# A change to a kernel

A Trainium2 kernel in Tile for eight cores. Each change is traced through the code before it is run; then its result is given, and at the end why.

## The reference

~~~python
import numpy as np
import jax
import jax.numpy as jnp
def _softmax(x, axis=-1):
    return jax.nn.softmax(x, axis=axis)
def _gelu(x):
    return jax.nn.gelu(x, approximate=True)
def _silu(x):
    return jax.nn.silu(x)
def _sigmoid(x):
    return jax.nn.sigmoid(x)
def _layernorm(x, axis=-1, eps=1e-5):
    m = jnp.mean(x, axis=axis, keepdims=True)
    v = jnp.var(x, axis=axis, keepdims=True)
    return (x - m) / jnp.sqrt(v + eps)
def _scatter_add(tgt, idx, src, axis=0):
    return tgt.at[idx].add(src)
def _segment_sum(src, seg, n):
    return jax.ops.segment_sum(src, seg, n)
kernel_name = 'mk_rec_standalone_d1_rec_724ae1'
def setup_float32(seed: int = 0):
    np.random.seed(seed)
    _w = jnp.asarray
    def _rec_inputs():
        import jax
        import jax.numpy as jnp
        _rk = jax.random.key(0)
        r_feature_emb = 7.22013e-05 + 1.00017 * jax.random.normal(jax.random.fold_in(_rk, 1), (4096, 32, 64), jnp.float32)
        return r_feature_emb
    r_feature_emb = _rec_inputs()
    def _L0_rec_setup():
        import jax, jax.numpy as jnp
        import numpy as np
        from itertools import combinations
        NUM_FIELDS = 32
        EMBED = 64
        PAIRS = np.array(list(combinations(range(NUM_FIELDS), 2)), dtype=np.int32)
        key = jax.random.key(0)
        k1, k2 = jax.random.split(key)
        feature_emb = jax.random.normal(k1, (4096, NUM_FIELDS, EMBED), dtype=jnp.float32)
        W = jax.random.normal(k2, (PAIRS.shape[0], EMBED, EMBED), dtype=jnp.float32) * (1.0 / np.sqrt(EMBED))
        return {'feature_emb': feature_emb, 'W': W}
    _L0_rec_all = _L0_rec_setup()
    _L0_rec_in = {k: v for k, v in _L0_rec_all.items() if k in ('W', )}
    del _L0_rec_all
    return {
        "r_feature_emb": r_feature_emb,
        "L0_rec_W": _L0_rec_in["W"],
    }
def reference_float32(r_feature_emb, L0_rec_W):
    import jax
    import jax.numpy as jnp
    def _L0_rec_ref(feature_emb, W):
        import jax, jax.numpy as jnp
        import numpy as np
        from itertools import combinations
        NUM_FIELDS = 32
        EMBED = 64
        PAIRS = np.array(list(combinations(range(NUM_FIELDS), 2)), dtype=np.int32)
        idx_i = jnp.asarray(PAIRS[:, 0])
        idx_j = jnp.asarray(PAIRS[:, 1])
        v_i = feature_emb[:, idx_i, :]
        v_j = feature_emb[:, idx_j, :]
        proj = jnp.einsum('bpe,pfe->bpf', v_i, W)
        return proj * v_j
    y = _L0_rec_ref(r_feature_emb, L0_rec_W)
    return y
_drawn_inputs = setup_float32
def setup_float32(seed=0):
    import zlib
    import numpy as np
    out = dict(_drawn_inputs(seed))
    spreads = {}
    factors = {}
    for name, (base, spread) in spreads.items():
        noise = np.random.default_rng([zlib.crc32(name.encode()), seed]).standard_normal(out[name].shape)
        drawn = base * np.exp(spread * noise) if base else spread * noise
        out[name] = jnp.asarray(drawn.astype(out[name].dtype))
    for name, factor in factors.items():
        out[name] = (out[name] * factor).astype(out[name].dtype)
    return out
def setup_inputs():
    return {k: jnp.asarray(v).astype(jnp.bfloat16) for k, v in setup_float32(0).items()}
def reference(**inputs):
    out = reference_float32(**{k: v.astype(jnp.float32) for k, v in inputs.items()})
    return jax.tree.map(lambda v: v.astype(jnp.bfloat16), out)
~~~

## The kernel

This version passes the check below.

~~~python
from contextlib import ExitStack
from concourse import bass, mybir
from concourse.libnrt import PhysicalAddress, get_dma_mask_from_physical, logical_to_physical_core_id
from concourse.masks import make_identity
NF = 32
E = 64
NP = 496
CP = 32
SUB = 8
HEAD = 2 * SUB
NEAR = HEAD + 1
NT = 4
NB = 3
LAG = 2
GROUPS = [list(range(8))]
OPENING = [(1, 2), (4, 5, 6), (3, 7)]
STEADY = [(1, 2, 5, 6), (3, 7, 4)]
LENDER = 4
BORROWERS = (0, 1)
BF = mybir.dt.bfloat16
F32 = mybir.dt.float32
ENG = mybir.EngineType
OFF = [i * (NF - 1) - i * (i - 1) // 2 for i in range(NF)]
def input_shard_spec():
    return {"r_feature_emb": (("core_a", "core_b", "hbm"), None, None)}
def segments(p0, p1):
    out = []
    for i in range(NF - 1):
        lo, hi = max(p0, OFF[i]), min(p1, OFF[i] + NF - 1 - i)
        if lo < hi:
            out.append((i, lo, hi, i + 1 + lo - OFF[i]))
    return out
def chip_cores(arm):
    me = arm.logical % 8
    return me, [logical_to_physical_core_id(arm.logical - me + r, arm.node_id_4) for r in range(8)]
def kernel(tc, ins, outs):
    nc = tc.nc
    x = ins["r_feature_emb"].rearrange("(t b) f e -> t b (f e)", b=128)
    w = ins["L0_rec_W"].rearrange("p f e -> (p f) e")
    out = outs[0].rearrange("(k t b) p f -> k t b (p f)", b=128, t=NT)
    chunks = [(0, HEAD)] + [(p, p + CP) for p in range(HEAD, NP, CP)]
    rounds = [(c, t) for c in range(len(chunks)) for t in range(NT)]
    with (
        tc.sbuf_pool(name="const", bufs=1) as const,
        tc.sbuf_pool(name="wt", bufs=2) as wt_pool,
        tc.sbuf_pool(name="xt", bufs=4) as xt_pool,
        tc.sbuf_pool(name="stage", bufs=6) as st_pool,
        tc.sbuf_pool(name="slots", bufs=1) as sl_pool,
        tc.psum_pool(name="pt", bufs=2) as pt_pool,
        tc.psum_pool(name="pm", bufs=3) as pm_pool,
        tc.manual_schedule(engines={ENG.SP, ENG.PE, ENG.Activation, ENG.DVE, ENG.Pool}),
        ExitStack() as stack,
    ):
        slots = [[None] + [sl_pool.tile([128, CP * E], BF, name=f"slot{b}_{p}") for p in range(1, 8)] for b in range(NB)]
        wns = [const.tile([128, (b - a) // SUB, 4, E], BF, name=f"wn{a}") for a, b in chunks]
        cc = stack.enter_context(
            tc.collective(
                replica_groups=GROUPS,
                shared_outs=[s[:] for sl in slots for s in sl[1:]] + [wn[:] for wn in wns[1:]],
                sems=3 + NB + len(OPENING) + (NB - 1) * len(STEADY),
                alternate_barrier_sems=True,
            )
        )
        books, done, credit, pool = cc.sems[0], cc.sems[1:3], cc.sems[3 : 3 + NB], cc.sems[3 + NB :]
        landed = [[pool.pop() for _ in (STEADY if b else OPENING)] for b in range(NB)]
        def arrivals(rnd):
            return STEADY if rnd else OPENING
        warm = const.tile([128, 1], BF, name="warm")
        nc.vector.memset(warm[:], 0.0)
        nc.scalar.copy(warm[:], warm[:])
        ident = const.tile([128, 128], BF, name="ident")
        make_identity(nc, ident[:])
        xs = [const.tile([128, NEAR * E], BF, name=f"x{t}") for t in range(NT)]
        far = const.tile([128, NT, (NF - NEAR) * E], BF, name="far")
        near = NEAR * E
        first = (SUB + 1) * E
        def load_w(c, **kw):
            p0, p1 = chunks[c]
            src = w[p0 * E : p1 * E, :].rearrange("(u q s) e -> q u (s e)", q=128, s=4)
            nc.sync.dma_start(out=wns[c][:].rearrange("q u s e -> q u (s e)"), in_=src, **kw)
        def load_x(t, a, b, **kw):
            nc.sync.dma_start(out=xs[t][:, a:b], in_=x[t][:, a:b], **kw)
        def load_far(**kw):
            nc.sync.dma_start(out=far[:], in_=x[:, :, near:].rearrange("t b c -> b t c"), **kw)
        def field(t, i, n=1):
            src, lo = (xs[t][:], i) if i < NEAR else (far[:, t, :], i - NEAR)
            return src[:, lo * E : (lo + n) * E]
        load_w(0)
        load_x(0, 0, first)
        load_x(0, first, near)
        for t in range(1, NT):
            load_x(t, 0, near)
        pid = nc.sync.partition_id()
        root = pid == 0
        peer = pid != 0
        reader = pid > BORROWERS[-1]
        load_w(1, cond=reader)
        load_far(cond=root)
        def flip_w(c, wt, u, m, copies):
            ps = pt_pool.tile([E, 8, 128], BF, name="ps")
            for k in range(m):
                for s in range(4):
                    nc.tensor.transpose(ps[:, 4 * k + s, :], wns[c][:, u + k, s, :], ident[:])
            for k in range(m):
                copies[k](
                    wt[:, (u + k) * 512 : (u + k + 1) * 512].rearrange("e (q s) -> e q s", s=4),
                    ps[:, 4 * k : 4 * k + 4, :].rearrange("e s q -> e q s"),
                )
        def flip_x(c, t, copy):
            fields = [i for i, *_ in segments(*chunks[c])]
            ps = pt_pool.tile([E, 8, 128], BF, name="ps")
            xt = xt_pool.tile([E, 8, 128], BF, name="xt")
            for k, i in enumerate(fields):
                nc.tensor.transpose(ps[:, k, :], field(t, i), ident[:])
            copy(xt[:, : len(fields), :], ps[:, : len(fields), :])
            return xt, fields[0]
        def project(c, xt, i0, wt, pm, h, b):
            p0, p1 = chunks[c]
            for i, lo, hi, j in segments(b, b + SUB):
                nc.tensor.matmul(
                    pm[:, (lo - h) * E : (hi - h) * E],
                    xt[:, i - i0, :],
                    wt[:, (lo - p0) * E : (hi - p0) * E],
                    start=True,
                    stop=True,
                )
        def scale(c, t, st, pm, h, a, b):
            p0, p1 = chunks[c]
            for i, lo, hi, j in segments(a, b):
                cut = min(max(lo + NEAR - j, lo), hi)
                for u, v in ((lo, cut), (cut, hi)):
                    if u < v:
                        nc.vector.tensor_mul(
                            st[:, (u - p0) * E : (v - p0) * E],
                            pm[:, (u - h) * E : (v - h) * E],
                            field(t, j + u - lo, v - u),
                        )
        def store(k, c, t, src, a, b):
            p0, p1 = chunks[c]
            nc.sync.dma_start(
                out=out[k, t][:, a * E : b * E], in_=src[:, (a - p0) * E : (b - p0) * E], cond=root
            )
        stages = []
        def loan(rnd):
            c = rnd // NT + 1
            return (c, LENDER) if (rnd == 0 or rnd > NT and rnd % NT == 1) and c < len(chunks) else (None, None)
        def settle(rnd):
            lent, lender = loan(rnd)
            for arm in tc.SwitchCoreId([ENG.Pool], n=128):
                me, phys = chip_cores(arm)
                if me:
                    used = [stages[rnd][:]]
                    n = get_dma_mask_from_physical(arm.pa.phys, phys[0]).bit_count()
                    if me == lender:
                        used.append(wns[lent][:])
                        n += sum(get_dma_mask_from_physical(arm.pa.phys, phys[q]).bit_count() for q in BORROWERS)
                    cc.wait_inc(done[rnd % 2], n, acquire_for_writing=used, block_collective=True)
                elif rnd >= NB:
                    cc.wait_inc(done[rnd % 2], 7, block_collective=True)
        def exchange(rnd):
            c, t = rounds[rnd]
            p0, p1 = chunks[c]
            cols = (p1 - p0) * E
            buf = rnd % NB
            sl = slots[buf]
            st = stages[rnd]
            lent, lender = loan(rnd)
            for arm in tc.SwitchCoreId([ENG.Pool], n=128):
                me, phys = chip_cores(arm)
                def path(r):
                    to = PhysicalAddress.from_phys(phys[r], node_id=arm.node_id_4)
                    return to, get_dma_mask_from_physical(arm.pa.phys, phys[r])
                to, mask = path(0 if me else 1)
                late = loan(0 if rnd == 2 else rnd - 1)[0] if rnd >= 2 else None
                if me in BORROWERS[1:] and late:
                    n = get_dma_mask_from_physical(phys[LENDER], phys[me]).bit_count()
                    cc.wait_inc(books, n, acquire=[wns[late][:]], block_collective=True)
                if me:
                    (group,) = [g for g, who in enumerate(arrivals(rnd)) if me in who]
                    if rnd >= NB:
                        cc.wait_inc(credit[buf], 1, block_collective=True)
                    cc.remote_dma(
                        sl[me][:, :cols],
                        st[:, :cols],
                        remote_sem=landed[buf][group],
                        local_sem=done[rnd % 2],
                        dma_engine_mask=mask,
                        pid=to.pnc,
                        routing_id=to.rid,
                    )
                    if me == lender:
                        for q in BORROWERS:
                            to, mask = path(q)
                            cc.remote_dma(
                                wns[lent][:],
                                wns[lent][:],
                                remote_sem=books if q else landed[buf][group],
                                local_sem=done[rnd % 2],
                                dma_engine_mask=mask,
                                pid=to.pnc,
                                routing_id=to.rid,
                            )
                else:
                    if rnd >= NB:
                        signals, free = [], 0xFFFF
                        for p in range(1, 8):
                            to, mask = path(p)
                            bit = mask & free & -(mask & free)
                            free &= ~bit
                            signals.append(
                                bass.RemoteDMATransfer(
                                    srcs=[],
                                    dsts=[bass.Dst(None, rid=to.rid, pnc=to.pnc, write_sem=credit[buf].sem)],
                                    dma_engine_mask=bit,
                                )
                            )
                        nc.gpsimd.clobber_nop([nc.gpsimd.lower_ap(s[:]) for s in sl[1:]])
                        cc.remote_dma_fused(signals, local_sem=done[rnd % 2])
                    elif rnd == 0:
                        cc.wait_entry_barrier(synchronizes=[])
                    for g, who in enumerate(arrivals(rnd)):
                        n = sum(
                            get_dma_mask_from_physical(phys[p], phys[0]).bit_count() * (2 if p == lender else 1)
                            for p in who
                        )
                        got = [sl[p][:] for p in who] + ([wns[lent][:]] if lender in who else [])
                        cc.wait_inc(landed[buf][g], n, acquire=got)
        def drain(rnd, who):
            c, t = rounds[rnd]
            for p in who:
                store(p, c, t, slots[rnd % NB][p], *chunks[c])
        near_peers, *others = OPENING
        order = {1: [(0, near_peers)], 3: [(1, who) for who in STEADY]}
        for k in range(2, len(rounds)):
            order.setdefault(min(k + LAG, len(rounds) - 1), []).extend((k, who) for who in arrivals(k))
        wt = None
        pieces = [0, 1, *range(len(rounds) - 6, len(rounds))]
        for rnd, (c, t) in enumerate(rounds):
            p0, p1 = chunks[c]
            n = (p1 - p0) // SUB
            if rnd == 0:
                wt = wt_pool.tile([E, CP * E], BF, name="wt")
                flip_w(c, wt, 0, 1, [nc.scalar.copy])
                flips = [flip_x(c, t, nc.vector.tensor_copy)]
                flip_w(c, wt, 1, 1, [nc.vector.tensor_copy])
            elif t == 0:
                wt = wt_pool.tile([E, CP * E], BF, name="wt")
                for u in range(0, n, 2):
                    flip_w(c, wt, u, 2, [nc.scalar.copy] * 2)
            if 0 < rnd < len(rounds) - 1:
                flips.append(flip_x(*rounds[rnd + 1], nc.scalar.copy))
            xt, i0 = flips[rnd]
            st = st_pool.tile([128, CP * E], BF, name="st")
            stages.append(st)
            step = 2 * SUB if c else SUB
            for h in range(p0, p1, step):
                pm = pm_pool.tile([128, 2 * SUB * E], F32, name="pm")
                for b in range(h, h + step, SUB):
                    project(c, xt, i0, wt, pm, h, b)
                if rnd == 0 and h == p0:
                    flips.append(flip_x(*rounds[1], nc.scalar.copy))
                scale(c, t, st, pm, h, h, h + step)
                if rnd in pieces:
                    store(0, c, t, st, h, h + step)
            if rnd not in pieces:
                store(0, c, t, st, p0, p1)
            if rnd >= 2:
                settle(rnd - 2)
            if rnd == NB:
                for who in others:
                    drain(0, who)
            exchange(rnd)
            if rnd == 2:
                load_far(cond=peer)
            if 2 <= rnd - 1 < len(chunks):
                load_w(rnd - 1, cond=reader)
            for k, who in order.get(rnd, ()):
                drain(k, who)
        for k in range(len(rounds) - 2, len(rounds)):
            settle(k)
~~~

## The check

Each version is built for the chip and then run in the instruction-level simulator with its race detector on. The run must end, and the outputs must be finite and agree with the reference within bounds. A version can fail by a data race, a semaphore race, a deadlock, NaN or inf, wrong values, a read of memory that it has not written, or a refusal by the build. The simulator fills memory that was never written with NaN and refuses most reads of bytes that still belong to an earlier tile. Tile gives a tile its slot at its first write; tiles of one tag take their slots in the order in which the code first writes them, while other ready work may be reordered; a deadlock over slots is found when the kernel is built. The race detector takes semaphore waits and drains, with what follows from them, as order. Queue order serves between TensorE's matmuls and transposes, except in the row-tile case below; on another engine it does not order a compute instruction's write after an earlier compute instruction's read, whatever the distance. It also counts as data races, when nothing orders them, two engines on one PSUM bank and 32-partition quadrant, reads included; two matmuls from different row tiles of one tiling mode into one bank and quadrant; and two Pool instructions in which different Q7 cores both read or both write the same 16 partitions, the cores being counted from each operand's start partition. A wait on an engine's compute instruction covers its earlier compute instructions. Most reads of SBUF or PSUM bytes last written under another tensor's name are refused, padding included.

## Change 1, to the kernel above

~~~diff
--- before.py
+++ after.py
@@ -57,11 +57,11 @@
             tc.collective(
                 replica_groups=GROUPS,
                 shared_outs=[s[:] for sl in slots for s in sl[1:]] + [wn[:] for wn in wns[1:]],
-                sems=3 + NB + len(OPENING) + (NB - 1) * len(STEADY),
+                sems=3 + len(OPENING) + (NB - 1) * len(STEADY),
                 alternate_barrier_sems=True,
             )
         )
-        books, done, credit, pool = cc.sems[0], cc.sems[1:3], cc.sems[3 : 3 + NB], cc.sems[3 + NB :]
+        books, done, pool = cc.sems[0], cc.sems[1:3], cc.sems[3:]
         landed = [[pool.pop() for _ in (STEADY if b else OPENING)] for b in range(NB)]
         def arrivals(rnd):
             return STEADY if rnd else OPENING
@@ -178,7 +178,7 @@
                 if me:
                     (group,) = [g for g, who in enumerate(arrivals(rnd)) if me in who]
                     if rnd >= NB:
-                        cc.wait_inc(credit[buf], 1, block_collective=True)
+                        cc.wait_inc(landed[buf][0], 1, block_collective=True)
                     cc.remote_dma(
                         sl[me][:, :cols],
                         st[:, :cols],
@@ -210,7 +210,7 @@
                             signals.append(
                                 bass.RemoteDMATransfer(
                                     srcs=[],
-                                    dsts=[bass.Dst(None, rid=to.rid, pnc=to.pnc, write_sem=credit[buf].sem)],
+                                    dsts=[bass.Dst(None, rid=to.rid, pnc=to.pnc, write_sem=landed[buf][0].sem)],
                                     dma_engine_mask=bit,
                                 )
                             )
~~~

### Trace

1. The diff in order.
 - Hunk 1: `sems=` drops the `NB` term, from 3+3+3+4 = 13 to 10. `credit` disappears and `pool` becomes `cc.sems[3:]`.
 - Hunk 2: a peer's wait in rounds from `NB` on moves from `credit[buf]` to `landed[buf][0]`, still for 1.
 - Hunk 3: the root's fused signals write `landed[buf][0].sem` on each peer.
 - No buffer, PSUM bank, tag or shape is touched.

2. Semaphore indices. `books` is sems[0], `done` is sems[1:3], and `pool` is sems[3:10], seven entries. `landed` pops three for b=0 (`OPENING`) and two each for b=1 and b=2 (`STEADY`): 3+2+2 = 7. So landed[0] = [9, 8, 7], landed[1] = [6, 5], landed[2] = [4, 3]. The pool empties exactly, and nothing overlaps `books` or `done`. No other line of the printed code names `credit`.

3. Does `landed[buf][0]` exist for every credit round? buf = rnd % 3, and each list has at least two entries. Index 0 is valid in every arm, and it does not depend on `group`.

4. Who increments `landed[buf][0]`, and on which core? The data sends use `to, mask = path(0 if me else 1)`. For a peer that is core 0, so `remote_sem=landed[buf][group]` rises on core 0. The lender's extra send takes `remote_sem=books if q else landed[buf][group]`: q=0 raises core 0's landed, q=1 raises core 1's `books`. The root's signals loop `for p in range(1, 8)`, so they raise landed[buf][0] on cores 1 to 7 only. The Trainium skill's overview gives 256 hardware semaphores per NeuronCore, so one index on two cores is two counters. Core 0's counter takes data arrivals only; a peer's takes credits only.

5. Can a data arrival meet a peer's credit wait? That would need a data send aimed at a peer with a landed semaphore. The only data sent to a peer is the loan to core 1, and it raises `books`. No arrival reaches the peer's counter.

6. Can a credit meet the root's arrival wait? The range starts at p=1, and the root never waits on a credit. The root's `cc.wait_inc(landed[buf][g], n, acquire=got)` still counts only the masks of `who`, plus the lender's second send.

7. First trips. In rounds 0 to 2, `if rnd >= NB` is false, so no peer waits on landed and no credit goes out. Peers' sems 9, 6 and 4 stay at their start value. Round 0 raises core 0's sems 9, 8 and 7 through the three opening groups. Round 3, buf 0: the root signals sem 9 on seven peers, each with one `bit` of the mask; each peer waits for 1 and then sends to core 0's sem 9 or 8 according to its `STEADY` group.

8. Could a second credit arrive before the first is consumed? Round 6 reuses buf 0. The root issues round 6's credits after its round 3 waits on landed[0][0] and [1], and those need every peer's round 3 data. A peer sends that data only after its round 3 credit wait on the same Pool stream. Round 5 has buf 2 and sem 4, so it is separate. The last round follows the same chain with its own buf.

9. Does `wait_inc` keep a count shared by all arms, so that n on the root and 1 on the peers would disagree? `done[rnd % 2]` is already waited with mask counts in peer arms and with 7 in the root arm, and the root skips rounds 0 to 2. `books` is waited by core 1 alone. Different amounts per arm on one handle are therefore part of the working scheme, and the new use has that form. The body of `wait_inc` is not printed.

10. What order came with the credit? The root still has `clobber_nop` on all seven slots before the fused signals, and `local_sem=done[rnd % 2]` with the root's wait for 7 is untouched. A peer still waits before overwriting its slot on core 0. The protection of the slots against the drains' reads is carried by the same two instructions.

11. A cycle of waits? Peer round 3 needs a root signal, the root signal needs drains of round 0, and those need arrivals from round 0. Renaming the counter adds no edge.

12. Weighing. The riskiest new access is the peer's wait on a semaphore whose handle also names data arrival. It is closed by `path(0 if me else 1)` together with `range(1, 8)`, which put the two kinds of increment on different cores. What remains is an unprinted builder check on one handle with two roles. The forecast is that it passes.

Verdict before the run: it passes the check (chance of passing: 87 in 100).

### Result

The version failed with a semaphore race.

~~~text
concourse.bass_interp.WorkerRaceCondition: Worker process crashed during simulation: 2 (exit code 1), 3 (exit code 1), 4 (exit code 1), 5 (exit code 1), 6 (exit code 1), 7 (exit code 1), 8 (exit code 1)
Worker 2 raised bass_rust.SemaphoreRace: core 0 (I-1008) increments semaphore 110:collective_9_88 from 32 to 33 and is ordered neither after SP (I-78417)'s wait for it >= 32 nor after Pool (I-30560) (incremented it to 32), which that wait counted: on hardware it may land first and be what that wait saw instead.
(The other workers' errors are in this exception's `raised`, and on stderr.)
~~~

## Trying a fix

On worker 2 a credit from core 0 raises semaphore 110 from 32 to 33, unordered against that core's SP wait for 32 and the Pool increment to 32. Arms may announce different totals; the join pads the smaller, and later users wait for the largest. In round 0 the root announces `landed[0][0]` for peers 1 and 2, likely 32; a peer announces nothing, so its Pool pads, and `drain(0, near_peers)` waits there too. `write_sem=landed[buf][0].sem` put credits on that padded counter. Round 3's credit follows only round 0's data, sent before the padding. All three buffers share this. Each credit must follow a later round's data from every peer, sent after the padding; blocking on the root's arrivals supplies that without restoring `credit`.

~~~diff
--- before.py
+++ after.py
@@ -225,5 +225,5 @@
                         )
                         got = [sl[p][:] for p in who] + ([wns[lent][:]] if lender in who else [])
-                        cc.wait_inc(landed[buf][g], n, acquire=got)
+                        cc.wait_inc(landed[buf][g], n, acquire=got, block_collective=True)
         def drain(rnd, who):
             c, t = rounds[rnd]
~~~

The root's Pool now waits for all arrivals of round 2 before round 3's credits. Peers send round 1 and 2 data after Pool has padded round 0, so every credit follows the increment that SP counted; later rounds repeat this. Counts and space stay the same. No cycle appears, since a round's data needs only credits already sent. The main risk is that the padding is placed elsewhere or is not ordered before the next send. Chance of passing: 77 in 100.

The patched version passed the check.

The pass confirms that holding the root's Pool for each round's arrivals orders the credits; the patched version was not run on a chip. It cures the race with more order than needed: round 3's credits now follow round 2's data, where round 1's suffice. A wait before the signals could be narrower. "A round's data needs only credits already sent" leaves out core 1's wait on `books`, without a cycle.

## Why change 1 failed

The rule that decides is the join's padding to the largest total, and the Pool increment in the message is its trace. Before the change `credit[buf]` was announced in peer arms alone, so nothing was padded on a peer before a credit. On a chip nothing would be harmed by this: a peer's early SP wait guards only `cond=root` stores, which are off, and its later Pool wait still needs padding plus credit.

The trace in hindsight. Step 9 raised the deciding question, whether arms that announce different amounts share a count, and closed it with "Different amounts per arm on one handle are therefore part of the working scheme". That `done` takes unequal totals does not show that a remote signal may be added to a padded counter.

Step 7's "Peers' sems 9, 6 and 4 stay at their start value" is false: the message shows Pool raising one on a peer. Its "no peer waits on landed" is false as well, since that peer's SP waits on it. Step 4's "a peer's takes credits only" falls too: it counts remote sends but not local padding. Step 5's "No arrival reaches the peer's counter" is true of remote data but does not cover the padding. Step 12's "It is closed by" rests on the same gap.

The printed code shows the shape: `landed` is announced in the root arm, while `drain` follows the join on every core.

Step 8's conclusion holds, but in the failing version the root's landed waits, without `block_collective`, execute nothing and do not hold its Pool. The order there runs through the drains that read the slots and the `clobber_nop` after them. In the patched version those waits do hold Pool.

To carry over. When a change gives one collective semaphore two roles in different core arms, count on each core the padding that the join adds for the other arm's total, and check that every remote increment is ordered after the local waits that count that padding but not the increment itself, or after all the increments that those waits counted, the padding among them.
